# A change to a kernel

A Trainium2 kernel in Tile for eight cores. Each change is traced through the code before it is run; then its result is given, and at the end why.

## The kernel

This version passes the check below.

~~~python
import math
from contextlib import ExitStack
import numpy as np
import concourse.bass as bass
from concourse import mybir
BF = mybir.dt.bfloat16
F32 = mybir.dt.float32
I32 = mybir.dt.int32
ACT = mybir.ActivationFunctionType
ALU = mybir.AluOpType
AX = mybir.AxisListType
SCALE = 1.0 / math.sqrt(8.0)
EPS = 1e-5
LN_C = math.log(3.2 / math.sqrt(8.0))
NB = 2
SB = 3
MB = 1
FW = 264
def input_shard_spec():
    return {"L0_attn_x": ("core_a", None, None)}
def rope_table():
    inv = 1.0 / 10000.0 ** (np.arange(0, 8, 2, dtype=np.float32) / 8)
    fr = np.outer(np.arange(1024, dtype=np.float32), inv).astype(np.float32)
    emb = np.concatenate([fr, fr], -1).astype(np.float64)
    sin = np.sin(emb)
    sin[:, 0:4] *= -1.0
    t = np.concatenate([np.cos(emb), sin], -1).astype(np.float32)
    t = t.reshape(8, 128, 16).transpose(1, 0, 2)
    return np.ascontiguousarray(np.concatenate([t, t], 1).reshape(128, 256))
def kernel(tc, ins, outs):
    nc = tc.nc
    out = outs[0]
    x = ins["L0_attn_x"]
    tab = nc.inline_tensor(rope_table(), name="rope_tab")
    pid = nc.sync.partition_id()
    quarter = pid % 4
    with (
        tc.sbuf_pool(name="cst", bufs=1) as cp,
        tc.sbuf_pool(name="wrk", bufs=2) as wp,
        tc.psum_pool(name="psc", bufs=SB) as psc,
        tc.psum_pool(name="pacc", bufs=1) as pacc,
        tc.psum_pool(name="pm", bufs=MB) as pm,
        ExitStack() as stack,
    ):
        order = stack.enter_context(tc.manual_schedule(engines={mybir.EngineType.PE, mybir.EngineType.Activation}))
        nc.scalar.preload_act_table_set("natural_log_exp_and_others")
        xk = cp.tile([128, 8, 256], BF, name="xk")
        cs = cp.tile([128, 8, 16], F32, name="cs")
        def load_x(i):
            off = ((quarter + i) % 4) * 256 if i else quarter * 256
            nc.sync.dma_start(out=xk[:, 2 * i : 2 * i + 2, :], in_=x[0, bass.ds(off, 256), :].rearrange("(t p) f -> p t f", p=128))
        wkv = cp.tile([128, 256], BF, name="wkv")
        wq = cp.tile([128, 2, 256], BF, name="wq")
        nc.scalar.dma_start(out=wkv[0:64, :], in_=ins["L0_attn_Wk"][:, :])
        load_x(0)
        nc.scalar.dma_start(out=wq[:], in_=ins["L0_attn_Wq"].rearrange("(c p) f -> p c f", p=128))
        nc.sync.dma_start(out=cs[:].rearrange("p t f -> p (t f)"), in_=tab[:, bass.ds(quarter * 32, 128)])
        nc.scalar.dma_start(out=wkv[64:128, :], in_=ins["L0_attn_Wv"][:, :])
        for i in range(1, 4):
            load_x(i)
        wz = cp.tile([128, 512], BF, name="wz")
        nc.vector.memset(wz[:], 0.0)
        ones = cp.tile([128, 128], BF, name="ones")
        nc.vector.memset(ones[:], 1.0)
        idb = cp.tile([128, 128], BF, name="idb")
        nc.gpsimd.memset(idb[:], 0.0)
        nc.gpsimd.affine_select(
            out=idb[:], in_=idb[:], compare_op=ALU.not_equal, fill=1.0, base=0, pattern=[[-1, 128]], channel_multiplier=1
        )
        epst = cp.tile([128, 1], F32, name="epst")
        nc.vector.memset(epst[:], EPS)
        tiny = cp.tile([128, 1], F32, name="tiny")
        nc.vector.memset(tiny[:], 1e-12)
        Kp = cp.tile([128, 8, 2, 4, 32], BF, name="Kp")
        Qp = cp.tile([128, 2, 4, 2, 4, 32], BF, name="Qp")
        Va = cp.tile([128, 8, 8, 32], BF, name="Va")
        nc.vector.memset(Kp[:].rearrange("p a b c d -> p (a b c d)"), 0.0)
        nc.vector.memset(Kp[:, :, :, :, 8:9].rearrange("p a b c d -> p (a b c) d"), -1.0)
        nc.vector.memset(Qp[:, 0].rearrange("p b c d e -> p (b c d e)"), 0.0)
        def warm(n, cols=512):
            w = pacc.tile([128, 512], F32, name="warm", tag="acc")
            for _ in range(n):
                nc.tensor.matmul(w[:, 0:cols], lhsT=wz[:, 0:128], rhs=wz[:, 0:cols], start=True, stop=True)
        WT = cp.tile([128, 2, 384], BF, name="WT")
        ws = cp.tile([128, 384], F32, name="ws")
        wj = cp.tile([64, 256], F32, name="wj")
        wsq = cp.tile([64, 1], F32, name="wsq")
        bm = cp.tile([64, 8], F32, name="bm")
        bmw = cp.tile([64, 8], BF, name="bmw")
        kss = cp.tile([128, 8], F32, name="kss")
        stats = cp.tile([128, 8, 6], F32, name="stats")
        mv = cp.tile([128, 8, 2], F32, name="mv")
        lnv = cp.tile([128, 8, 1], F32, name="lnv")
        rstd = cp.tile([128, 8, 1], F32, name="rstd")
        negm = cp.tile([128, 8, 1], F32, name="negm")
        csr = cp.tile([128, 8, 16], F32, name="csr")
        def ln_stats(i):
            nc.vector.bn_stats(stats[:, i, :], xk[:, i])
            nc.vector.bn_aggr(mv[:, i, :], stats[:, i, :])
        def ln_finish(a, b):
            nc.scalar.activation(lnv[:, a:b, :], mv[:, a:b, 1:2], ACT.Ln, bias=epst[:])
            nc.scalar.activation(rstd[:, a:b, :], lnv[:, a:b, :], ACT.Exp, scale=-0.5)
            nc.vector.tensor_scalar(negm[:, a:b, :], mv[:, a:b, 0:1], -1.0, None, ALU.mult)
            nc.vector.tensor_tensor(csr[:, a:b, :], cs[:, a:b, :], rstd[:, a:b, :].broadcast_to([128, b - a, 16]), ALU.mult)
        xT = cp.tile([128, 8, 2, 128], BF, name="xT")
        def x_transpose(i0, n, eng):
            pt = psc.tile([128, n, 2, 128], BF, name="pt", tag="sc")
            for k in range(n):
                for ic in range(2):
                    nc.tensor.transpose(pt[:, k, ic, :], xk[:, i0 + k, ic * 128 : ic * 128 + 128], idb[:])
            o = xT[:, i0 : i0 + n].rearrange("p a b c -> p (a b c)")
            i = pt[:].rearrange("p a b c -> p (a b c)")
            if eng == "s":
                nc.scalar.copy(o, i)
            else:
                nc.vector.tensor_copy(o, i)
        def rope(eng, dst, src, c, n, tmp):
            shape = list(src.shape)
            cc = c[:, :, 0:8].unsqueeze(2).broadcast_to(shape)
            lo = c[:, :, 8:12].unsqueeze(2).broadcast_to(shape[:3] + [4])
            hi = c[:, :, 12:16].unsqueeze(2).broadcast_to(shape[:3] + [4])
            eng.tensor_tensor(tmp[0], src, cc, ALU.mult)
            eng.tensor_tensor(tmp[1][:, :, :, 0:4], src[:, :, :, 4:8], lo, ALU.mult)
            eng.tensor_tensor(tmp[1][:, :, :, 4:8], src[:, :, :, 0:4], hi, ALU.mult)
            eng.tensor_tensor(dst, tmp[0], tmp[1], ALU.add)
        KT = cp.tile([128, 8, 2, 128], BF, name="KT")
        own = {}
        def own_project(t, parts):
            po = psc.tile([128, NB, 512], F32, name="po", tag="sc")
            kq = cp.tile([128, 384], F32, name=f"kq{t}")
            own[t] = kq
            for ic in range(2):
                nc.tensor.matmul(po[:, 0, 0:384], lhsT=xT[:, t, ic, :], rhs=WT[:, ic, :], start=ic == 0, stop=ic == 1)
            return [
                lambda c0=c0, c1=c1: nc.vector.scalar_tensor_tensor(
                    kq[:, c0:c1], ws[:, c0:c1], negm[:, t, :], po[:, 0, c0:c1], ALU.mult, ALU.add
                )
                for c0, c1 in parts
            ]
        def k_rope(eng, k0, n, src):
            tk = wp.tile([128, 2, n, 8, 8], F32, name=f"tk{n}")
            rope(
                eng, Kp[:, k0 : k0 + n].rearrange("p k h g s -> p k (h g) s")[:, :, :, 0:8], src, csr[:, k0 : k0 + n, :], n, [tk[:, 0], tk[:, 1]]
            )
        def k_trans(k0, n, eng):
            pt = pm.tile([128, n, 2, 128], BF, name="ptk", tag="m")
            for k in range(n):
                for h in range(2):
                    nc.tensor.transpose(pt[:, k, h, :], Kp[:, k0 + k, h].rearrange("p g s -> p (g s)"), idb[:])
            o, i = KT[:, k0 : k0 + n].rearrange("p k h t -> p (k h t)"), pt[:].rearrange("p k h t -> p (k h t)")
            if eng == "v":
                nc.vector.tensor_copy(o, i)
            else:
                nc.scalar.copy(o, i)
        def v_scale(eng, k, src):
            eng.tensor_scalar(Va[:, k, :, 0:8], src.rearrange("p (h d) -> p h d", d=8), rstd[:, k, :], None, ALU.mult)
        def k_pair(k0):
            pk = pm.tile([128, 2, 128], F32, name="pk", tag="m")
            kc = wp.tile([128, 2, 128], F32, name="kc")
            for k in range(2):
                for ic in range(2):
                    nc.tensor.matmul(pk[:, k, :], lhsT=xT[:, k0 + k, ic, :], rhs=WT[:, ic, 0:128], start=ic == 0, stop=ic == 1)
            for k in range(2):
                nc.vector.scalar_tensor_tensor(kc[:, k, :], ws[:, 0:128], negm[:, k0 + k, :], pk[:, k, :], ALU.mult, ALU.add)
            k_rope(nc.vector, k0, 2, kc[:, :, 0:64].rearrange("p k (g d) -> p k g d", d=8))
            for k in range(2):
                v_scale(nc.gpsimd, k0 + k, kc[:, k, 64:128])
        QT = [[cp.tile([128, 4, 128], BF, name=f"QT{t}{h}") for h in range(2)] for t in range(2)]
        sbias = cp.tile([128, 2, 1], F32, name="sbias")
        def q_part(t, h0, nh):
            n = nh * 4
            src = own[t][:, 128 + h0 * 128 : 128 + (h0 + nh) * 128]
            qd = Qp[:, t, :, h0 : h0 + nh].rearrange("p r h g s -> p (h g) r s")
            sq = wp.tile([128, n * 4, 8], F32, name=f"sq{n}")
            s3 = src.rearrange("p (h d) -> p h d", d=8)
            nc.vector.tensor_tensor(sq[:], s3, s3, ALU.mult)
            q2 = wp.tile([128, n * 4], F32, name=f"q2{n}")
            nc.vector.tensor_reduce(q2[:], sq[:], AX.X, ALU.add)
            pr = wp.tile([128, n, 4], F32, name=f"pr{n}")
            nc.vector.tensor_tensor(
                pr[:], q2[:].rearrange("p (j r) -> p j r", r=4), kss[:, h0 * 4 : h0 * 4 + n].unsqueeze(2).broadcast_to([128, n, 4]), ALU.mult
            )
            lnp = wp.tile([128, n, 4], F32, name=f"lnp{n}")
            nc.scalar.activation(lnp[:], pr[:], ACT.Ln, bias=tiny[:])
            nc.scalar.activation(qd[:, :, :, 8], lnp[:], ACT.Exp, bias=sbias[:, t, :], scale=0.5)
            tq = wp.tile([128, 2, n, 4, 8], F32, name=f"tq{n}")
            c = csr[:, t : t + 1, :].broadcast_to([128, n, 16])
            rope(nc.vector, qd[:, :, :, 0:8], src.rearrange("p (j r d) -> p j r d", r=4, d=8), c, n, [tq[:, 0], tq[:, 1]])
        def q_trans(t, h, eng):
            pt = pm.tile([128, 4, 128], BF, name="ptq", tag="m")
            for r in range(4):
                nc.tensor.transpose(pt[:, r, :], Qp[:, t, r, h].rearrange("p g s -> p (g s)"), idb[:])
            if eng == "v":
                nc.vector.tensor_copy(QT[t][h][:], pt[:])
            else:
                nc.vector.tensor_copy(QT[t][h][:, 0:2], pt[:, 0:2])
                nc.scalar.copy(QT[t][h][:, 2:4], pt[:, 2:4])
        warm(9)
        nc.scalar.activation(wj[:], wkv[0:64, :], ACT.Square, accum_out=wsq[:])
        nc.vector.tensor_reduce(bm[:], idb[0:64, 0:64].rearrange("p (g d) -> p g d", d=8), AX.X, ALU.add)
        nc.vector.tensor_scalar(bmw[:], bm[:], wsq[:], None, ALU.mult)
        ln_stats(0)
        x_transpose(0, 1, "s")
        pw = psc.tile([128, 2, 384], BF, name="pw", tag="sc")
        def wq_transpose(oc):
            for ic in range(2):
                nc.tensor.transpose(pw[:, ic, 128 + oc * 128 : 256 + oc * 128], wq[:, oc, ic * 128 : ic * 128 + 128], idb[:])
        wq_transpose(0)
        for ic in range(2):
            nc.tensor.transpose(pw[:, ic, 0:128], wkv[:, ic * 128 : ic * 128 + 128], idb[:])
        nc.vector.tensor_copy(WT[:, :, 0:256], pw[:, :, 0:256])
        wq_transpose(1)
        nc.scalar.copy(WT[:, :, 256:384], pw[:, :, 256:384])
        ln_finish(0, 1)
        nc.vector.tensor_scalar(sbias[:, 0, :], lnv[:, 0, :], -0.5, LN_C, ALU.mult, ALU.add)
        pws = pm.tile([128, 512], F32, name="pws", tag="m")
        nc.tensor.matmul(pws[:, 384:392], lhsT=ones[0:64, :], rhs=bmw[:], start=True, stop=True)
        for c0, c1 in ((0, 256), (256, 384)):
            for ic in range(2):
                nc.tensor.matmul(pws[:, c0:c1], lhsT=ones[:], rhs=WT[:, ic, c0:c1], start=ic == 0, stop=ic == 1)
            nc.vector.tensor_copy(ws[:, c0:c1], pws[:, c0:c1])
        nc.vector.tensor_copy(kss[:], pws[:, 384:392])
        first = own_project(0, ((0, 128), (128, 256), (256, 384)))
        first[1]()
        first[0]()
        k_rope(nc.gpsimd, 0, 1, own[0][:, 0:64].rearrange("p (k g d) -> p k g d", k=1, d=8))
        q_part(0, 0, 1)
        x_transpose(1, 1, "v")
        x_transpose(2, 2, "s")
        k_trans(0, 1, "s")
        q_trans(0, 0, "both")
        first[2]()
        nc.gpsimd.memset(Va[:].rearrange("p a b c -> p (a b c)"), 0.0)
        nc.gpsimd.memset(Va[:, :, :, 8:9].rearrange("p a b d -> p (a b) d"), 1.0)
        v_scale(nc.gpsimd, 0, own[0][:, 64:128])
        nc.gpsimd.memset(Qp[:, 1].rearrange("p b c d e -> p (b c d e)"), 0.0)
        fin = [cp.tile([128, 256], BF, name="fin0"), cp.tile([128, FW], BF, name="fin1")]
        nc.gpsimd.memset(fin[1][:, 256:FW], 0.0)
        wo = cp.tile([128, 2, 256], BF, name="wo")
        rw = cp.tile([128, 2, 8], BF, name="rw")
        wg = cp.tile([128, 8, 2, 128], BF, name="wg")
        wu = cp.tile([128, 8, 2, 128], BF, name="wu")
        wd = cp.tile([128, 8, 256], BF, name="wd")
        sg = cp.tile([128, 2, 256], BF, name="sg")
        su = cp.tile([128, 2, 256], BF, name="su")
        sd = cp.tile([128, 2, 256], BF, name="sd")
        def ffn_loads():
            for w, src in (
                (rw[:], ins["L0_ffn_router_w"].rearrange("(c p) e -> p c e", p=128)),
                (wo[:], ins["L0_attn_Wo"].rearrange("(c p) f -> p c f", p=128)),
                (sg[:], ins["L0_ffn_shared_gate"].rearrange("(p c) f -> p c f", c=2)),
                (su[:], ins["L0_ffn_shared_up"].rearrange("(p c) f -> p c f", c=2)),
                (wg[:], ins["L0_ffn_w_gate"].rearrange("e (p c) f -> p e c f", c=2)),
                (wu[:], ins["L0_ffn_w_up"].rearrange("e (p c) f -> p e c f", c=2)),
                (wd[:], ins["L0_ffn_w_down"].rearrange("e p f -> p e f")),
                (sd[:], ins["L0_ffn_shared_down"].rearrange("(c p) f -> p c f", p=128)),
            ):
                corner = w[0:1, 0, 0:1] if len(w.shape) == 3 else w[0:1, 0, 0, 0:1]
                nc.gpsimd.tensor_copy(corner, csr[0:1, 0, 0:1])
                nc.gpsimd.dma_start(out=w, in_=src)
        wsr = cp.tile([128, 8], F32, name="wsr")
        res = cp.tile([128, 2, 256], F32, name="res")
        xn = cp.tile([128, 2, 256], BF, name="xn")
        xnT = cp.tile([128, 2, 256], BF, name="xnT")
        comb = cp.tile([128, 2, 8], BF, name="comb")
        hT = cp.tile([128, 10, 256], BF, name="hT")
        def ffn_prep():
            for t in range(2):
                nc.vector.tensor_scalar(xn[:, t, :], xk[:, t, :], negm[:, t, :], rstd[:, t, :], ALU.add, ALU.mult)
            pt = pm.tile([128, 2, 2, 128], BF, name="ptx", tag="m")
            for ic in range(2):
                for t in range(2):
                    nc.tensor.transpose(pt[:, ic, t, :], xn[:, t].rearrange("p (f c) -> p c f", c=2)[:, ic, :], idb[:])
            nc.vector.tensor_copy(xnT[:].rearrange("p a b -> p (a b)"), pt[:].rearrange("p a b c -> p (a b c)"))
        def router():
            pr = pm.tile([128, 3, 8], F32, name="prt", tag="m")
            for ic in range(2):
                nc.tensor.matmul(pr[:, 2, :], lhsT=ones[:], rhs=rw[:, ic, :], start=ic == 0, stop=ic == 1)
            for t in range(2):
                for ic in range(2):
                    nc.tensor.matmul(pr[:, t, :], lhsT=xT[:, t, ic, :], rhs=rw[:, ic, :], start=ic == 0, stop=ic == 1)
            nc.vector.tensor_copy(wsr[:], pr[:, 2, :])
            for t in range(2):
                lg = wp.tile([128, 8], F32, name="lg")
                nc.vector.scalar_tensor_tensor(lg[:], wsr[:], negm[:, t, :], pr[:, t, :], ALU.mult, ALU.add)
                nc.vector.tensor_scalar(lg[:], lg[:], rstd[:, t, :], None, ALU.mult)
                m8 = wp.tile([128, 8], F32, name="m8")
                nc.vector.max(m8[:], lg[:])
                nm = wp.tile([128, 1], F32, name="nm")
                nc.vector.tensor_scalar(nm[:], m8[:, 0:1], -1.0, None, ALU.mult)
                pe = wp.tile([128, 8], F32, name="pe")
                nc.scalar.activation(pe[:], lg[:], ACT.Exp, bias=nm[:])
                sm = wp.tile([128, 1], F32, name="sm")
                nc.vector.tensor_reduce(sm[:], pe[:], AX.X, ALU.add)
                rs = wp.tile([128, 1], F32, name="rs")
                nc.vector.reciprocal(rs[:], sm[:])
                mk = wp.tile([128, 8], F32, name="mk")
                nc.vector.tensor_scalar(mk[:], lg[:], m8[:, 1:2], 0.5, ALU.is_ge, ALU.mult)
                nc.vector.scalar_tensor_tensor(comb[:, t, :], pe[:], rs[:], mk[:], ALU.mult, ALU.mult)
        def ffn_block(b):
            pg = pm.tile([128, 2, 256], F32, name="pg", tag="m")
            for n, (w, s) in enumerate(((wg, sg), (wu, su))):
                for ic in range(2):
                    l = w[:, b, ic, :] if b < 8 else s[:, ic, (b - 8) * 128 : (b - 8) * 128 + 128]
                    nc.tensor.matmul(pg[:, n, :], lhsT=l, rhs=xnT[:, ic, :], start=ic == 0, stop=ic == 1)
            th = wp.tile([128, 256], F32, name="th")
            nc.scalar.activation(th[:], pg[:, 0, :], ACT.Tanh, scale=0.5)
            a = wp.tile([128, 256], F32, name="ag")
            nc.vector.scalar_tensor_tensor(a[:], th[:], 1.0, pg[:, 0, :], ALU.add, ALU.mult)
            if b >= 8:
                nc.vector.scalar_tensor_tensor(hT[:, b, :], a[:], 0.5, pg[:, 1, :], ALU.mult, ALU.mult)
                return
            h = wp.tile([128, 256], F32, name="hh")
            nc.vector.tensor_tensor(h[:], a[:], pg[:, 1, :], ALU.mult)
            hs[b] = h
        hs = {}
        def ffn_comb(b):
            h = hs.pop(b)
            pc = pm.tile([128, 256], F32, name="pc", tag="m")
            for t in range(2):
                nc.tensor.matmul(pc[:, t * 128 : t * 128 + 128], lhsT=comb[:, t, b : b + 1].broadcast_to([128, 128]), rhs=idb[:], start=True, stop=True)
            nc.vector.tensor_tensor(hT[:, b, :], h[:], pc[:], ALU.mult)
        def ffn_down(t):
            py = pm.tile([128, 256], F32, name="py", tag="m")
            for b in range(10):
                w = wd[:, b, :] if b < 8 else sd[:, b - 8, :]
                nc.tensor.matmul(py[:], lhsT=hT[:, b, t * 128 : t * 128 + 128], rhs=w, start=b == 0, stop=b == 9)
            nc.vector.tensor_tensor(res[:, t, :], py[:], xk[:, t, :], ALU.add)
        WoT = cp.tile([128, 2, 256], BF, name="WoT")
        def wo_prep():
            pt = pm.tile([128, 2, 2, 128], BF, name="ptw", tag="m")
            for fc in range(2):
                for oc in range(2):
                    nc.tensor.transpose(pt[:, fc, oc, :], wo[:, oc, fc * 128 : fc * 128 + 128], idb[:])
            nc.vector.tensor_copy(WoT[:].rearrange("p a b -> p (a b)"), pt[:].rearrange("p a b c -> p (a b c)"))
        units = [(0, 0), (0, 1), (1, 0), (1, 1)]
        items = [(u, kt, g) for u in range(4) for kt in range(8) for g in range(4)]
        aT = cp.tile([128, 2, 2, 128], BF, name="aT")
        good = cp.tile([128, 4, 16], BF, name="good")
        state = {}
        def finish_a(u, acc, last):
            ab = wp.tile([128, 4, 128], BF, name="ab")
            f = acc[:].rearrange("p (r q) -> p r q", r=4)
            if last:
                nc.vector.tensor_copy(ab[:, 0:2], f[:, 0:2])
                nc.scalar.copy(ab[:, 2:4], f[:, 2:4])
            else:
                nc.vector.tensor_copy(ab[:], f)
            state[u] = ab
        def finish_b(u, check):
            ab = state[u]
            pt = pm.tile([128, 4, 4, 32], BF, name="pta", tag="m")
            for r in range(4):
                nc.tensor.transpose(pt[:, r].rearrange("p g s -> p (g s)"), ab[:, r, :], idb[:])
            sums = wp.tile([128, 4, 4], F32, name="sums")
            nc.vector.tensor_copy(sums[:], pt[:, :, :, 8])
            rd = wp.tile([128, 4, 4], F32, name="rd")
            nc.vector.reciprocal(rd[:], sums[:])
            at = wp.tile([128, 4, 4, 8], BF, name="at")
            nc.vector.tensor_tensor(
                at[:].rearrange("p g r d -> p r g d"), pt[:, :, :, 0:8], rd[:].unsqueeze(3).broadcast_to([128, 4, 4, 8]), ALU.mult
            )
            state[u] = at
            if check:
                low = wp.tile([128, 16], F32, name="low")
                sf = sums[:].rearrange("p a b -> p (a b)")
                nc.gpsimd.tensor_scalar(low[:], sf, 1e-30, None, ALU.is_ge)
                high = wp.tile([128, 16], F32, name="high")
                nc.gpsimd.tensor_scalar(high[:], sf, 1e30, None, ALU.is_le)
                nc.gpsimd.tensor_tensor(good[:, u, :], low[:], high[:], ALU.mult)
        def finish_c(u):
            t, h = units[u]
            p2 = pm.tile([128, 128], BF, name="pta2", tag="m")
            nc.tensor.transpose(p2[:], state.pop(u)[:].rearrange("p g r d -> p (g r d)"), idb[:])
            nc.vector.tensor_copy(aT[:, t, h, :], p2[:])
        def flag():
            pf = pm.tile([128, 64], F32, name="pf", tag="m")
            nc.tensor.matmul(pf[:], lhsT=ones[:], rhs=good[:].rearrange("p a b -> p (a b)"), start=True, stop=True)
            gm = wp.tile([128, 1], F32, name="gm")
            nc.vector.tensor_reduce(gm[:], pf[:], AX.X, ALU.min)
            nc.vector.tensor_scalar(fin[1][:, 256:257], gm[:], 127.5, None, ALU.is_lt)
        def project(t):
            po = pm.tile([128, 256], F32, name="pop", tag="m")
            for h in range(2):
                nc.tensor.matmul(po[:], lhsT=aT[:, t, h, :], rhs=WoT[:, h, :], start=h == 0, stop=h == 1)
            nc.vector.tensor_tensor(fin[t][:, 0:256], po[:], res[:, t, :], ALU.add)
        def send(t, every):
            with tc.collective(replica_groups=[list(range(8))], shared_outs=[every[:]], sems=1) as cc:
                (recv,) = cc.sems
                inc = cc.remote_dma_broadcast_einops(every[:], fin[t][:], remote_sem=recv, repeat="R p f -> S p R f")
                cc.wait_inc(recv, inc, acquire=[every[:]])
            o = out[:, :, :].flatten().rearrange("(r t p f) -> t p r f", t=2, p=128, f=256)[t]
            for b in range(2):
                (nc.sync if b == 0 else nc.scalar).dma_start(out=o[:, 4 * b : 4 * b + 4], in_=every[:, 4 * b : 4 * b + 4, 0:256])
        def attention(extra):
            acc = {}
            pbuf = {}
            def chunk(c):
                its = items[c * NB : c * NB + NB]
                n = len(its)
                s = psc.tile([128, NB, 512], F32, name="s", tag="sc")
                for i, (u, kt, g) in enumerate(its):
                    t, h = units[u]
                    nc.tensor.matmul(
                        s[:, i, :],
                        lhsT=KT[32 * g : 32 * g + 32, kt, h, :],
                        rhs=QT[t][h][32 * g : 32 * g + 32].rearrange("p r q -> p (r q)"),
                        start=True,
                        stop=True,
                    )
                p = wp.tile([128, NB, 512], BF, name="pexp", bufs=6)
                nc.scalar.activation(p[:, 0:n].rearrange("p a b -> p (a b)"), s[:, 0:n].rearrange("p a b -> p (a b)"), ACT.Exp, scale=SCALE)
                for i, it in enumerate(its):
                    pbuf[it] = (p, i)
            def pv(m):
                u, kt = divmod(m, 8)
                t, h = units[u]
                if kt == 0:
                    acc[u] = pacc.tile([128, 512], F32, name="acc", tag="acc")
                for g in range(4):
                    p, i = pbuf.pop((u, kt, g))
                    nc.tensor.matmul(
                        acc[u][32 * g : 32 * g + 32, :], lhsT=Va[:, kt, 4 * h + g, :], rhs=p[:, i, :], start=kt == 0, stop=kt == 7, tile_position=(0, 32 * g)
                    )
                if kt == 7:
                    finish_a(u, acc.pop(u), u == 3)
            for m in range(32):
                for i, pos in enumerate("ab"):
                    chunk(2 * m + i)
                    for f in extra.get((m, pos), ()):
                        f()
                if m:
                    pv(m - 1)
            pv(31)
        every = [cp.tile([128, 8, 256], BF, name="every0"), cp.tile([128, 8, FW], BF, name="every1")]
        extra = {}
        def add(m, pos, *fs):
            extra.setdefault((m, pos), []).extend(fs)
        def tile1():
            for f in own_project(1, ((0, 384),)):
                f()
            k_rope(nc.vector, 1, 1, own[1][:, 0:64].rearrange("p (k g d) -> p k g d", k=1, d=8))
            v_scale(nc.gpsimd, 1, own[1][:, 64:128])
        def stats1():
            ln_stats(1)
            ln_finish(1, 2)
            nc.vector.tensor_scalar(sbias[:, 1, :], lnv[:, 1, :], -0.5, LN_C, ALU.mult, ALU.add)
        def rest_stats():
            for i in range(2, 8):
                ln_stats(i)
            ln_finish(2, 8)
        add(0, "a", stats1, tile1, ffn_loads)
        add(0, "b", rest_stats, lambda: k_trans(1, 1, "v"))
        add(1, "a", lambda: k_pair(2), lambda: x_transpose(4, 2, "v"))
        add(1, "b", lambda: k_trans(2, 2, "v"), lambda: x_transpose(6, 2, "v"))
        add(2, "a", lambda: k_pair(4), lambda: q_part(0, 1, 1))
        add(3, "a", lambda: k_trans(4, 2, "v"))
        add(3, "b", lambda: k_pair(6), lambda: q_part(1, 0, 2))
        add(4, "b", lambda: k_trans(6, 2, "v"))
        add(5, "a", lambda: q_trans(0, 1, "v"))
        add(5, "b", ffn_prep)
        add(6, "a", wo_prep)
        add(6, "b", router)
        for i in range(2):
            add(7 + i, "b", lambda i=i: ffn_block(8 + i))
        for b in range(8):
            add(9 + 2 * b, "b", lambda b=b: ffn_block(b))
            add(10 + 2 * b, "b", lambda b=b: ffn_comb(b))
        add(11, "a", lambda: finish_b(0, True))
        add(13, "a", lambda: finish_c(0), lambda: q_trans(1, 0, "v"))
        add(15, "a", lambda: q_trans(1, 1, "v"))
        add(19, "a", lambda: finish_b(1, True))
        add(21, "a", lambda: finish_c(1))
        add(26, "a", lambda: finish_b(2, True))
        add(26, "b", lambda: ffn_down(0))
        add(27, "a", lambda: finish_c(2))
        add(27, "b", lambda: ffn_down(1))
        add(28, "b", lambda: project(0), lambda: send(0, every[0]))
        attention(extra)
        finish_b(3, True)
        finish_c(3)
        project(1)
        flag()
        send(1, every[1])
        stack.close()
        bad = cp.tile([1, 1], I32, name="bad")
        nc.vector.tensor_reduce(bad[:], every[1][0:1, :, 256:257], AX.XY, ALU.max)
        redo = nc.values_load(bad[0:1, 0:1], min_val=0, max_val=1)
        with tc.If(redo > 0):
            for t in range(2):
                for h in range(2):
                    for g in range(4):
                        for r in range(4):
                            s = psc.tile([128, NB, 512], F32, name="smax", tag="sc")
                            for n in range(2):
                                nc.tensor.matmul(
                                    s[:, n, :],
                                    lhsT=QT[t][h][32 * g : 32 * g + 8, r, :],
                                    rhs=KT[32 * g : 32 * g + 8, 4 * n : 4 * n + 4, h, :],
                                    start=True,
                                    stop=True,
                                )
                            nc.vector.tensor_reduce(Qp[:, t, r, h, g, 8:9], s[:, 0:2].rearrange("p a b -> p (a b)"), AX.X, ALU.max)
                for h in range(2):
                    q_trans(t, h, "v")
            redo_extra = {}
            for u in range(3):
                redo_extra[8 * u + 9, "b"] = [lambda u=u: (finish_b(u, False), finish_c(u))]
            attention(redo_extra)
            finish_b(3, False)
            finish_c(3)
            for t in range(2):
                project(t)
                send(t, every[t])
~~~

## The check

Each version is built for the chip and then run in the instruction-level simulator with its race detector on. The run must end, and the outputs must be finite and agree with the reference within bounds. A version can fail by a data race, a semaphore race, a deadlock, NaN or inf, wrong values, a read of memory that it has not written, or a refusal by the build. The simulator fills memory that was never written with NaN and refuses most reads of bytes that still belong to an earlier tile. Tile gives a tile its slot at its first write; tiles of one tag take their slots in the order in which the code first writes them, while other ready work may be reordered; a deadlock over slots is found when the kernel is built.

## Change 1, to the kernel above

~~~diff
--- before.py
+++ after.py
@@ -42,7 +42,7 @@
         tc.psum_pool(name="pm", bufs=MB) as pm,
         ExitStack() as stack,
     ):
-        order = stack.enter_context(tc.manual_schedule(engines={mybir.EngineType.PE, mybir.EngineType.Activation}))
+        order = stack.enter_context(tc.manual_schedule())
         nc.scalar.preload_act_table_set("natural_log_exp_and_others")
         xk = cp.tile([128, 8, 256], BF, name="xk")
         cs = cp.tile([128, 8, 16], F32, name="cs")
@@ -55,9 +55,28 @@
         load_x(0)
         nc.scalar.dma_start(out=wq[:], in_=ins["L0_attn_Wq"].rearrange("(c p) f -> p c f", p=128))
         nc.sync.dma_start(out=cs[:].rearrange("p t f -> p (t f)"), in_=tab[:, bass.ds(quarter * 32, 128)])
-        nc.scalar.dma_start(out=wkv[64:128, :], in_=ins["L0_attn_Wv"][:, :])
+        nc.sync.dma_start(out=wkv[64:128, :], in_=ins["L0_attn_Wv"][:, :])
         for i in range(1, 4):
             load_x(i)
+        wo = cp.tile([128, 2, 256], BF, name="wo")
+        rw = cp.tile([128, 2, 8], BF, name="rw")
+        wg = cp.tile([128, 8, 2, 128], BF, name="wg")
+        wu = cp.tile([128, 8, 2, 128], BF, name="wu")
+        wd = cp.tile([128, 8, 256], BF, name="wd")
+        sg = cp.tile([128, 2, 256], BF, name="sg")
+        su = cp.tile([128, 2, 256], BF, name="su")
+        sd = cp.tile([128, 2, 256], BF, name="sd")
+        for w, src in (
+            (rw, ins["L0_ffn_router_w"].rearrange("(c p) e -> p c e", p=128)),
+            (wo, ins["L0_attn_Wo"].rearrange("(c p) f -> p c f", p=128)),
+            (sg, ins["L0_ffn_shared_gate"].rearrange("(p c) f -> p c f", c=2)),
+            (su, ins["L0_ffn_shared_up"].rearrange("(p c) f -> p c f", c=2)),
+            (wg, ins["L0_ffn_w_gate"].rearrange("e (p c) f -> p e c f", c=2)),
+            (wu, ins["L0_ffn_w_up"].rearrange("e (p c) f -> p e c f", c=2)),
+            (wd, ins["L0_ffn_w_down"].rearrange("e p f -> p e f")),
+            (sd, ins["L0_ffn_shared_down"].rearrange("(c p) f -> p c f", p=128)),
+        ):
+            nc.sync.dma_start(out=w[:], in_=src)
         wz = cp.tile([128, 512], BF, name="wz")
         nc.vector.memset(wz[:], 0.0)
         ones = cp.tile([128, 128], BF, name="ones")
@@ -97,11 +116,15 @@
         def ln_stats(i):
             nc.vector.bn_stats(stats[:, i, :], xk[:, i])
             nc.vector.bn_aggr(mv[:, i, :], stats[:, i, :])
-        def ln_finish(a, b):
+        def ln_log(a, b):
+            nc.vector.tensor_scalar(negm[:, a:b, :], mv[:, a:b, 0:1], -1.0, None, ALU.mult)
             nc.scalar.activation(lnv[:, a:b, :], mv[:, a:b, 1:2], ACT.Ln, bias=epst[:])
+        def ln_exp(a, b):
             nc.scalar.activation(rstd[:, a:b, :], lnv[:, a:b, :], ACT.Exp, scale=-0.5)
-            nc.vector.tensor_scalar(negm[:, a:b, :], mv[:, a:b, 0:1], -1.0, None, ALU.mult)
+            if a < 2:
+                nc.vector.tensor_scalar(sbias[:, a, :], lnv[:, a, :], -0.5, LN_C, ALU.mult, ALU.add)
             nc.vector.tensor_tensor(csr[:, a:b, :], cs[:, a:b, :], rstd[:, a:b, :].broadcast_to([128, b - a, 16]), ALU.mult)
+        sbias = cp.tile([128, 2, 1], F32, name="sbias")
         xT = cp.tile([128, 8, 2, 128], BF, name="xT")
         def x_transpose(i0, n, eng):
             pt = psc.tile([128, n, 2, 128], BF, name="pt", tag="sc")
@@ -124,19 +147,15 @@
             eng.tensor_tensor(tmp[1][:, :, :, 4:8], src[:, :, :, 0:4], hi, ALU.mult)
             eng.tensor_tensor(dst, tmp[0], tmp[1], ALU.add)
         KT = cp.tile([128, 8, 2, 128], BF, name="KT")
-        own = {}
-        def own_project(t, parts):
-            po = psc.tile([128, NB, 512], F32, name="po", tag="sc")
-            kq = cp.tile([128, 384], F32, name=f"kq{t}")
-            own[t] = kq
+        own, own_ps = {}, {}
+        def own_project(t, c0, c1):
+            if t not in own:
+                own_ps[t] = psc.tile([128, NB, 512], F32, name="po", tag="sc")
+                own[t] = cp.tile([128, 384], F32, name=f"kq{t}")
             for ic in range(2):
-                nc.tensor.matmul(po[:, 0, 0:384], lhsT=xT[:, t, ic, :], rhs=WT[:, ic, :], start=ic == 0, stop=ic == 1)
-            return [
-                lambda c0=c0, c1=c1: nc.vector.scalar_tensor_tensor(
-                    kq[:, c0:c1], ws[:, c0:c1], negm[:, t, :], po[:, 0, c0:c1], ALU.mult, ALU.add
-                )
-                for c0, c1 in parts
-            ]
+                nc.tensor.matmul(own_ps[t][:, 0, c0:c1], lhsT=xT[:, t, ic, :], rhs=WT[:, ic, c0:c1], start=ic == 0, stop=ic == 1)
+        def own_center(t, c0, c1):
+            nc.vector.scalar_tensor_tensor(own[t][:, c0:c1], ws[:, c0:c1], negm[:, t, :], own_ps[t][:, 0, c0:c1], ALU.mult, ALU.add)
         def k_rope(eng, k0, n, src):
             tk = wp.tile([128, 2, n, 8, 8], F32, name=f"tk{n}")
             rope(
@@ -154,38 +173,45 @@
                 nc.scalar.copy(o, i)
         def v_scale(eng, k, src):
             eng.tensor_scalar(Va[:, k, :, 0:8], src.rearrange("p (h d) -> p h d", d=8), rstd[:, k, :], None, ALU.mult)
+        pair = {}
         def k_pair(k0):
             pk = pm.tile([128, 2, 128], F32, name="pk", tag="m")
             kc = wp.tile([128, 2, 128], F32, name="kc")
             for k in range(2):
                 for ic in range(2):
-                    nc.tensor.matmul(pk[:, k, :], lhsT=xT[:, k0 + k, ic, :], rhs=WT[:, ic, 0:128], start=ic == 0, stop=ic == 1)
+                    nc.tensor.matmul(pk[:, k, :], lhsT=xT[:, k0 + k, ic, :], rhs=WT[:, ic, 256:384], start=ic == 0, stop=ic == 1)
             for k in range(2):
-                nc.vector.scalar_tensor_tensor(kc[:, k, :], ws[:, 0:128], negm[:, k0 + k, :], pk[:, k, :], ALU.mult, ALU.add)
+                nc.vector.scalar_tensor_tensor(kc[:, k, :], ws[:, 256:384], negm[:, k0 + k, :], pk[:, k, :], ALU.mult, ALU.add)
+            pair[k0] = kc
+        def k_pair_rope(k0):
+            kc = pair[k0]
             k_rope(nc.vector, k0, 2, kc[:, :, 0:64].rearrange("p k (g d) -> p k g d", d=8))
             for k in range(2):
                 v_scale(nc.gpsimd, k0 + k, kc[:, k, 64:128])
         QT = [[cp.tile([128, 4, 128], BF, name=f"QT{t}{h}") for h in range(2)] for t in range(2)]
-        sbias = cp.tile([128, 2, 1], F32, name="sbias")
-        def q_part(t, h0, nh):
-            n = nh * 4
-            src = own[t][:, 128 + h0 * 128 : 128 + (h0 + nh) * 128]
-            qd = Qp[:, t, :, h0 : h0 + nh].rearrange("p r h g s -> p (h g) r s")
-            sq = wp.tile([128, n * 4, 8], F32, name=f"sq{n}")
-            s3 = src.rearrange("p (h d) -> p h d", d=8)
+        lnp = {}
+        def q_src(t, h):
+            return own[t][:, (1 - h) * 128 : (2 - h) * 128]
+        def q_log(t, h):
+            sq = wp.tile([128, 16, 8], F32, name="sq")
+            s3 = q_src(t, h).rearrange("p (h d) -> p h d", d=8)
             nc.vector.tensor_tensor(sq[:], s3, s3, ALU.mult)
-            q2 = wp.tile([128, n * 4], F32, name=f"q2{n}")
+            q2 = wp.tile([128, 16], F32, name="q2")
             nc.vector.tensor_reduce(q2[:], sq[:], AX.X, ALU.add)
-            pr = wp.tile([128, n, 4], F32, name=f"pr{n}")
+            pr = wp.tile([128, 4, 4], F32, name="pr")
             nc.vector.tensor_tensor(
-                pr[:], q2[:].rearrange("p (j r) -> p j r", r=4), kss[:, h0 * 4 : h0 * 4 + n].unsqueeze(2).broadcast_to([128, n, 4]), ALU.mult
+                pr[:], q2[:].rearrange("p (j r) -> p j r", r=4), kss[:, h * 4 : h * 4 + 4].unsqueeze(2).broadcast_to([128, 4, 4]), ALU.mult
             )
-            lnp = wp.tile([128, n, 4], F32, name=f"lnp{n}")
-            nc.scalar.activation(lnp[:], pr[:], ACT.Ln, bias=tiny[:])
-            nc.scalar.activation(qd[:, :, :, 8], lnp[:], ACT.Exp, bias=sbias[:, t, :], scale=0.5)
-            tq = wp.tile([128, 2, n, 4, 8], F32, name=f"tq{n}")
-            c = csr[:, t : t + 1, :].broadcast_to([128, n, 16])
-            rope(nc.vector, qd[:, :, :, 0:8], src.rearrange("p (j r d) -> p j r d", r=4, d=8), c, n, [tq[:, 0], tq[:, 1]])
+            lnp[t, h] = wp.tile([128, 4, 4], F32, name="lnp", bufs=4)
+            nc.scalar.activation(lnp[t, h][:], pr[:], ACT.Ln, bias=tiny[:])
+        def q_dst(t, h):
+            return Qp[:, t, :, h].rearrange("p r g s -> p g r s")
+        def q_exp(t, h):
+            nc.scalar.activation(q_dst(t, h)[:, :, :, 8], lnp[t, h][:], ACT.Exp, bias=sbias[:, t, :], scale=0.5)
+        def q_rope(t, h):
+            tq = wp.tile([128, 2, 4, 4, 8], F32, name="tq")
+            c = csr[:, t : t + 1, :].broadcast_to([128, 4, 16])
+            rope(nc.vector, q_dst(t, h)[:, :, :, 0:8], q_src(t, h).rearrange("p (j r d) -> p j r d", r=4, d=8), c, 4, [tq[:, 0], tq[:, 1]])
         def q_trans(t, h, eng):
             pt = pm.tile([128, 4, 128], BF, name="ptq", tag="m")
             for r in range(4):
@@ -195,69 +221,59 @@
             else:
                 nc.vector.tensor_copy(QT[t][h][:, 0:2], pt[:, 0:2])
                 nc.scalar.copy(QT[t][h][:, 2:4], pt[:, 2:4])
-        warm(9)
+        Q1, Q0, K, V = (0, 128), (128, 256), (256, 320), (320, 384)
+        warm(6)
         nc.scalar.activation(wj[:], wkv[0:64, :], ACT.Square, accum_out=wsq[:])
         nc.vector.tensor_reduce(bm[:], idb[0:64, 0:64].rearrange("p (g d) -> p g d", d=8), AX.X, ALU.add)
         nc.vector.tensor_scalar(bmw[:], bm[:], wsq[:], None, ALU.mult)
-        ln_stats(0)
-        x_transpose(0, 1, "s")
         pw = psc.tile([128, 2, 384], BF, name="pw", tag="sc")
         def wq_transpose(oc):
             for ic in range(2):
-                nc.tensor.transpose(pw[:, ic, 128 + oc * 128 : 256 + oc * 128], wq[:, oc, ic * 128 : ic * 128 + 128], idb[:])
+                nc.tensor.transpose(pw[:, ic, 128 - oc * 128 : 256 - oc * 128], wq[:, oc, ic * 128 : ic * 128 + 128], idb[:])
+        for ic in range(2):
+            nc.tensor.transpose(pw[:, ic, 256:320], wkv[0:64, ic * 128 : ic * 128 + 128], idb[0:64, 0:64])
         wq_transpose(0)
-        for ic in range(2):
-            nc.tensor.transpose(pw[:, ic, 0:128], wkv[:, ic * 128 : ic * 128 + 128], idb[:])
-        nc.vector.tensor_copy(WT[:, :, 0:256], pw[:, :, 0:256])
-        wq_transpose(1)
-        nc.scalar.copy(WT[:, :, 256:384], pw[:, :, 256:384])
-        ln_finish(0, 1)
-        nc.vector.tensor_scalar(sbias[:, 0, :], lnv[:, 0, :], -0.5, LN_C, ALU.mult, ALU.add)
+        nc.vector.tensor_copy(WT[:, :, 128:320], pw[:, :, 128:320])
+        warm(2, 256)
         pws = pm.tile([128, 512], F32, name="pws", tag="m")
-        nc.tensor.matmul(pws[:, 384:392], lhsT=ones[0:64, :], rhs=bmw[:], start=True, stop=True)
-        for c0, c1 in ((0, 256), (256, 384)):
+        def w_sums(c0, c1):
             for ic in range(2):
                 nc.tensor.matmul(pws[:, c0:c1], lhsT=ones[:], rhs=WT[:, ic, c0:c1], start=ic == 0, stop=ic == 1)
-            nc.vector.tensor_copy(ws[:, c0:c1], pws[:, c0:c1])
+        nc.tensor.matmul(pws[:, 384:392], lhsT=ones[0:64, :], rhs=bmw[:], start=True, stop=True)
+        x_transpose(0, 1, "s")
+        w_sums(128, 320)
+        ln_stats(0)
+        ln_log(0, 1)
+        ln_exp(0, 1)
+        nc.vector.tensor_copy(ws[:, 128:320], pws[:, 128:320])
         nc.vector.tensor_copy(kss[:], pws[:, 384:392])
-        first = own_project(0, ((0, 128), (128, 256), (256, 384)))
-        first[1]()
-        first[0]()
-        k_rope(nc.gpsimd, 0, 1, own[0][:, 0:64].rearrange("p (k g d) -> p k g d", k=1, d=8))
-        q_part(0, 0, 1)
-        x_transpose(1, 1, "v")
-        x_transpose(2, 2, "s")
-        k_trans(0, 1, "s")
-        q_trans(0, 0, "both")
-        first[2]()
+        own_project(0, 128, 320)
+        wq_transpose(1)
+        for ic in range(2):
+            nc.tensor.transpose(pw[:, ic, 320:384], wkv[64:128, ic * 128 : ic * 128 + 128], idb[64:128, 64:128])
+        own_center(0, *K)
+        k_rope(nc.gpsimd, 0, 1, own[0][:, 256:320].rearrange("p (k g d) -> p k g d", k=1, d=8))
+        own_center(0, *Q0)
+        q_log(0, 0)
+        q_exp(0, 0)
+        q_rope(0, 0)
+        nc.scalar.copy(WT[:, :, 0:128], pw[:, :, 0:128])
+        nc.scalar.copy(WT[:, :, 320:384], pw[:, :, 320:384])
+        x_transpose(1, 1, "s")
+        warm(4, 256)
+        pkq = pm.tile([128, 6, 128], BF, name="pkq", tag="m")
+        for h in range(2):
+            nc.tensor.transpose(pkq[:, h, :], Kp[:, 0, h].rearrange("p g s -> p (g s)"), idb[:])
+        for r in range(4):
+            nc.tensor.transpose(pkq[:, 2 + r, :], Qp[:, 0, r, 0].rearrange("p g s -> p (g s)"), idb[:])
+        nc.scalar.copy(KT[:, 0], pkq[:, 0:2])
+        nc.vector.tensor_copy(QT[0][0][:, 0:2], pkq[:, 2:4])
+        nc.scalar.copy(QT[0][0][:, 2:4], pkq[:, 4:6])
         nc.gpsimd.memset(Va[:].rearrange("p a b c -> p (a b c)"), 0.0)
         nc.gpsimd.memset(Va[:, :, :, 8:9].rearrange("p a b d -> p (a b) d"), 1.0)
-        v_scale(nc.gpsimd, 0, own[0][:, 64:128])
         nc.gpsimd.memset(Qp[:, 1].rearrange("p b c d e -> p (b c d e)"), 0.0)
         fin = [cp.tile([128, 256], BF, name="fin0"), cp.tile([128, FW], BF, name="fin1")]
         nc.gpsimd.memset(fin[1][:, 256:FW], 0.0)
-        wo = cp.tile([128, 2, 256], BF, name="wo")
-        rw = cp.tile([128, 2, 8], BF, name="rw")
-        wg = cp.tile([128, 8, 2, 128], BF, name="wg")
-        wu = cp.tile([128, 8, 2, 128], BF, name="wu")
-        wd = cp.tile([128, 8, 256], BF, name="wd")
-        sg = cp.tile([128, 2, 256], BF, name="sg")
-        su = cp.tile([128, 2, 256], BF, name="su")
-        sd = cp.tile([128, 2, 256], BF, name="sd")
-        def ffn_loads():
-            for w, src in (
-                (rw[:], ins["L0_ffn_router_w"].rearrange("(c p) e -> p c e", p=128)),
-                (wo[:], ins["L0_attn_Wo"].rearrange("(c p) f -> p c f", p=128)),
-                (sg[:], ins["L0_ffn_shared_gate"].rearrange("(p c) f -> p c f", c=2)),
-                (su[:], ins["L0_ffn_shared_up"].rearrange("(p c) f -> p c f", c=2)),
-                (wg[:], ins["L0_ffn_w_gate"].rearrange("e (p c) f -> p e c f", c=2)),
-                (wu[:], ins["L0_ffn_w_up"].rearrange("e (p c) f -> p e c f", c=2)),
-                (wd[:], ins["L0_ffn_w_down"].rearrange("e p f -> p e f")),
-                (sd[:], ins["L0_ffn_shared_down"].rearrange("(c p) f -> p c f", p=128)),
-            ):
-                corner = w[0:1, 0, 0:1] if len(w.shape) == 3 else w[0:1, 0, 0, 0:1]
-                nc.gpsimd.tensor_copy(corner, csr[0:1, 0, 0:1])
-                nc.gpsimd.dma_start(out=w, in_=src)
         wsr = cp.tile([128, 8], F32, name="wsr")
         res = cp.tile([128, 2, 256], F32, name="res")
         xn = cp.tile([128, 2, 256], BF, name="xn")
@@ -436,46 +452,57 @@
         extra = {}
         def add(m, pos, *fs):
             extra.setdefault((m, pos), []).extend(fs)
+        def rest_of_weights():
+            pr = pm.tile([128, 512], F32, name="pws2", tag="m")
+            for c0, c1 in ((0, 128), (320, 384)):
+                for ic in range(2):
+                    nc.tensor.matmul(pr[:, c0:c1], lhsT=ones[:], rhs=WT[:, ic, c0:c1], start=ic == 0, stop=ic == 1)
+            nc.vector.tensor_copy(ws[:, 320:384], pr[:, 320:384])
+            nc.vector.tensor_copy(ws[:, 0:128], pr[:, 0:128])
+            own_project(0, 0, 128)
+            own_project(0, 320, 384)
+            own_center(0, *V)
+            v_scale(nc.gpsimd, 0, own[0][:, 320:384])
         def tile1():
-            for f in own_project(1, ((0, 384),)):
-                f()
-            k_rope(nc.vector, 1, 1, own[1][:, 0:64].rearrange("p (k g d) -> p k g d", k=1, d=8))
-            v_scale(nc.gpsimd, 1, own[1][:, 64:128])
-        def stats1():
-            ln_stats(1)
-            ln_finish(1, 2)
-            nc.vector.tensor_scalar(sbias[:, 1, :], lnv[:, 1, :], -0.5, LN_C, ALU.mult, ALU.add)
-        def rest_stats():
-            for i in range(2, 8):
-                ln_stats(i)
-            ln_finish(2, 8)
-        add(0, "a", stats1, tile1, ffn_loads)
-        add(0, "b", rest_stats, lambda: k_trans(1, 1, "v"))
-        add(1, "a", lambda: k_pair(2), lambda: x_transpose(4, 2, "v"))
-        add(1, "b", lambda: k_trans(2, 2, "v"), lambda: x_transpose(6, 2, "v"))
-        add(2, "a", lambda: k_pair(4), lambda: q_part(0, 1, 1))
-        add(3, "a", lambda: k_trans(4, 2, "v"))
-        add(3, "b", lambda: k_pair(6), lambda: q_part(1, 0, 2))
-        add(4, "b", lambda: k_trans(6, 2, "v"))
-        add(5, "a", lambda: q_trans(0, 1, "v"))
+            own_project(1, 0, 384)
+            own_center(1, 256, 384)
+            k_rope(nc.vector, 1, 1, own[1][:, 256:320].rearrange("p (k g d) -> p k g d", k=1, d=8))
+            v_scale(nc.gpsimd, 1, own[1][:, 320:384])
+        def each(f, *args):
+            return [lambda a=a: f(*a) for a in args]
+        ln_stats(1)
+        ln_log(1, 2)
+        ln_exp(1, 2)
+        add(0, "a", rest_of_weights, tile1)
+        add(0, "b", *each(k_trans, (1, 1, "v")), *each(own_center, (0, 0, 128), (1, 0, 256)), *each(x_transpose, (2, 2, "v")))
+        add(0, "b", *each(ln_stats, (2,), (3,)), *each(ln_log, (2, 4)), *each(k_pair, (2,)))
+        add(1, "a", *each(ln_exp, (2, 4)), *each(k_pair_rope, (2,)), *each(x_transpose, (4, 2, "v")))
+        add(1, "b", *each(k_trans, (2, 2, "v")), *each(ln_stats, (4,), (5,)), *each(ln_log, (4, 6)), *each(k_pair, (4,)))
+        add(2, "a", *each(ln_exp, (4, 6)), *each(k_pair_rope, (4,)), *each(x_transpose, (6, 2, "v")))
+        add(2, "b", *each(k_trans, (4, 2, "v")), *each(ln_stats, (6,), (7,)), *each(ln_log, (6, 8)))
+        add(3, "a", *each(ln_exp, (6, 8)), *each(k_pair, (6,)), *each(k_pair_rope, (6,)))
+        add(3, "b", *each(q_log, (0, 1)))
+        add(4, "a", *each(k_trans, (6, 2, "v")), *each(q_exp, (0, 1)), *each(q_rope, (0, 1)))
+        add(4, "b", *each(q_log, (1, 0)), *each(q_log, (1, 1)))
+        add(5, "a", *each(q_trans, (0, 1, "v")), *each(q_exp, (1, 0), (1, 1)))
         add(5, "b", ffn_prep)
         add(6, "a", wo_prep)
         add(6, "b", router)
         for i in range(2):
-            add(7 + i, "b", lambda i=i: ffn_block(8 + i))
+            add(7 + i, "b", *each(ffn_block, (8 + i,)))
         for b in range(8):
-            add(9 + 2 * b, "b", lambda b=b: ffn_block(b))
-            add(10 + 2 * b, "b", lambda b=b: ffn_comb(b))
-        add(11, "a", lambda: finish_b(0, True))
-        add(13, "a", lambda: finish_c(0), lambda: q_trans(1, 0, "v"))
-        add(15, "a", lambda: q_trans(1, 1, "v"))
-        add(19, "a", lambda: finish_b(1, True))
-        add(21, "a", lambda: finish_c(1))
-        add(26, "a", lambda: finish_b(2, True))
-        add(26, "b", lambda: ffn_down(0))
-        add(27, "a", lambda: finish_c(2))
-        add(27, "b", lambda: ffn_down(1))
-        add(28, "b", lambda: project(0), lambda: send(0, every[0]))
+            add(9 + 2 * b, "b", *each(ffn_block, (b,)))
+            add(10 + 2 * b, "b", *each(ffn_comb, (b,)))
+        add(11, "a", *each(q_rope, (1, 0), (1, 1)), *each(finish_b, (0, True)))
+        add(13, "a", *each(finish_c, (0,)), *each(q_trans, (1, 0, "v")))
+        add(15, "a", *each(q_trans, (1, 1, "v")))
+        add(19, "a", *each(finish_b, (1, True)))
+        add(21, "a", *each(finish_c, (1,)))
+        add(26, "a", *each(finish_b, (2, True)))
+        add(26, "b", *each(ffn_down, (0,)))
+        add(27, "a", *each(finish_c, (2,)))
+        add(27, "b", *each(ffn_down, (1,)))
+        add(28, "b", *each(project, (0,)), *each(send, (0, every[0])))
         attention(extra)
         finish_b(3, True)
         finish_c(3)
~~~

### Trace

1. Hunks in order.
   - `tc.manual_schedule()` drops the engine set.
   - The Wv load moves from `nc.scalar` to `nc.sync`. All eight FFN loads move from gpsimd (with corner copies) to sync, at the start.
   - `ln_finish` splits into `ln_log` and `ln_exp`, and the latter also writes `sbias`.
   - `own_project` now takes a column range and keeps `own_ps[t]` (tag "sc") alive. `own_center` reads it.
   - WT and `ws` columns become Q1 0:128, Q0 128:256, K 256:320, V 320:384.
   - `k_pair` splits off `k_pair_rope`. `q_part` splits into `q_log`, `q_exp` and `q_rope`, with `lnp` at bufs=4.
   - The prologue is reordered, with 64-row transposes into `pw` and one `pkq` tile (tag "m").
   - The extras table is rewritten.

2. Schedule argument. Does full program order on every engine make a cycle? The printed lines do not define the default; the plain reading is that all engines follow code order. Each data edge then points backward in the code, so only slots held by a tile with a later access, or the collectives, can close a cycle. Steps 3, 4 and 11 take those.

3. Tag "sc", three slots of two banks each. First writes come in this order: `pw`, `pt`(0), `po`0, `pt`(1), `s`0, `po`1, `s`1, `pt`(2,2).
   - `po`0 is held until `own_center(0, 0, 128)` in (0,"b").
   - `pt`(1) takes the slot of `pt`(0) or of `pw`. The last readers of those, scalar copies, stand before it.
   - `s`0 takes the other.
   - `po`1 needs a slot while `po`0 is live. `pt`(1) was read by `nc.scalar.copy` before `s`0's exp, so its slot is free.
   - `s`1 needs `s`0's slot. The exp of chunk 0 precedes everything in (0,"a").
   - Before `pt`(2,2), `each(own_center, (0, 0, 128), (1, 0, 256))` releases both `po` tiles.
   A strict rotation of slots would put `po`1 on `po`0's slot and lock, because vector's `own_center(1, 256, 384)` precedes the release. Slots come from a free pool at first write, so that reading does not apply. No cycle.

4. Tag "m", one slot. `pws` is last read by `nc.vector.tensor_copy(kss[:], ...)`, and the next "m" tile is `pkq`, later. `pkq` is read by three copies before `pws2`. `pws2` is read by two vector copies before `ptk`. Each `pk` is read inside `k_pair`, and only `kc` in SBUF outlives it. No "m" tile is left waiting for a later one. `warm` tiles have no reader and share "acc" with `acc[0]`, first written in pv(0), after all of them.

5. PSUM columns and written bits. In `po`0, columns 128:320 are finished before `own_project(0, 0, 128)` starts with start=True. That start clears bits over the bank, not data. The group 0:128 closes before 320:384 starts, so no open partial sum is lost, and `own_center(0,0,128)` later reads intact data. `pws` and `pws2` also run each group to its end before the next. `pws2` is read only at 0:128 and 320:384, both written. `own_project(1, 0, 384)` writes all that is read.

6. The 64-row transposes. Input `wkv[64:128, ...]` and `idb[64:128, 64:128]` both start at partition 64, and that block of the identity is itself an identity. The output is 128 partitions by 64 bf16 columns at byte 640 of a row, even and word-aligned. Could two row tiles write the `pw` bank at once? The Trainium skill's PSUM page warns that different row tiles may collide in one bank. The rows 0:64 transposes are followed by full-row `wq_transpose(0)`, and the rows 64:128 ones come behind full-row `wq_transpose(1)`. The two half tiles are never neighbours, and between them the tensor engine's `w_sums(128, 320)` waits for vector's copy of `pw[:, :, 128:320]` into WT, which itself waits for the rows 0:64 transposes, so those are complete before the rows 64:128 ones. `pw` is 2·384·2 = 1536 bytes, one bank; `pkq` is 6·128·2 = 1536 bytes, one bank.

7. Column map. `128 - oc * 128` puts oc=0 in 128:256 and oc=1 in 0:128. `q_src(t, h)` gives 128:256 for h=0 and 0:128 for h=1, which agrees. Wk rows give 256:320 and Wv rows 320:384. `k_pair` takes 256:384, so `kc` 0:64 is K and 64:128 is V. In the prologue `ws[:, 128:320]` covers K and Q0. `ws[:, 320:384]` and `ws[:, 0:128]` are written in `rest_of_weights`, ahead of tile1's `own_center(1, 256, 384)` and every k_pair. The first scalar copies of WT 0:128 and 320:384 precede it too.

8. Statistics and keys. `ln_exp(0,1)` writes `rstd`, `sbias` and `csr` before `q_exp(0,0)` and the ropes; `sbias` is now created above the first call. `ln_stats(1)`, `ln_log(1,2)` and `ln_exp(1,2)` run before `attention`.
   - Pair 2: transpose, stats, `ln_log(2,4)` and `k_pair` in (0,"b"), exp and rope in (1,"a"), `k_trans` in (1,"b"), first used by chunk 4 at m=2.
   - Pair 4: `x_transpose` in (1,"a"), `k_pair` (1,"b"), rope (2,"a"), `k_trans` (2,"b"), used at m=4.
   - Pair 6: `x_transpose` (2,"a"), `k_pair` and rope (3,"a"), `k_trans` (4,"a"), used at m=6.
   - kt=1: `k_trans` in (0,"b"), used at m=1.
   V: `v_scale` of tiles 0 and 1 comes in (0,"a"), behind both Va memsets on gpsimd; pv(0) is at m=1, so it reads finished rows. Each later tile's `v_scale` sits next to its key rope.

9. Queries. For (0,0), `q_log`, `q_exp` and `q_rope` all precede `pkq`. For (0,1): log at (3,"b"), after `own_center(0,0,128)`; exp and rope at (4,"a"); transpose at (5,"a"); used at m=8. For t=1: logs (4,"b"), exps (5,"a"), ropes (11,"a"), transposes (13,"a") and (15,"a"), used at m=16 and m=24. Four `lnp` tiles meet four slots. Qp[:,1] is zeroed on gpsimd before `q_exp(1,0)`, and its transposes come after both writers. `q_dst` yields [128,4,4,32] as g, r, s, matching the kss factor per g. `kc` has two slots and at most two live tiles.

10. FFN loads on HWDGE. Would one of them cast? The DMA page allows casts only from GpSimd. x, Wk, Wq and Wv already go to BF tiles from sync and scalar without a cast. The dtype of the FFN inputs is not printed, so a float32 one would be refused at the build. One drawing function for all inputs makes that unlikely, but no line closes it. Shapes: `wg` moves 128 partitions of 8 contiguous runs of 512 bytes, far below 65,535 descriptors. All tiles are whole and written before `ffn_prep`, `wo_prep` and `router`; `ffn_prep` and `router` also read tile 0 and 1 statistics already written.

11. Collectives under full order. `send(0)` stands at (28,"b") on every core alike, with the send before the wait, so a gpsimd or scalar stall there waits only on peers' earlier work. `finish_b(3, True)` on gpsimd comes after and feeds only `send(1)`. The redo branch is behind `stack.close()` and uses the unchanged Qp, KT and QT layouts; `res`, WoT and `fin` persist.

12. Weighing. No ordering or layout fault was found. The riskiest access is `po`1's first write while `po`0 is live, closed by the scalar copy that releases `pt`(1) before it and by slots being taken from a free pool. What remains open is the default of `manual_schedule()` with the collectives inside (a deadlock if it goes badly) and the FFN input dtype on sync queues. The forecast is a pass.

Verdict before the run: it passes the check (chance of passing: 82 in 100).

### Result

The version passed the check.

## Why change 1 passed

A near version read memory that it had not written, or went out of bounds:

~~~text
concourse.bass_interp.WorkerFailure: Worker process crashed during simulation: 1 (exit code 1), 2 (exit code 1), 3 (exit code 1), 4 (exit code 1), 5 (exit code 1), 6 (exit code 1), 7 (exit code 1), 8 (exit code 1)
Worker 1 raised RuntimeError: Attempt to read data for sbuf tensor ws_162 (id: 27) accessed memory that's partially uninitialized
(The other workers' errors are in this exception's `raised`, and on stderr.)
~~~

From that version to this one:

~~~diff
--- before.py
+++ after.py
@@ -474,5 +474,5 @@
         ln_log(1, 2)
         ln_exp(1, 2)
-        add(0, "a", tile1, rest_of_weights)
+        add(0, "a", rest_of_weights, tile1)
         add(0, "b", *each(k_trans, (1, 1, "v")), *each(own_center, (0, 0, 128), (1, 0, 256)), *each(x_transpose, (2, 2, "v")))
         add(0, "b", *each(ln_stats, (2,), (3,)), *each(ln_log, (2, 4)), *each(k_pair, (2,)))
~~~

The fragile place is `ws`, which is now filled in two parts. The prologue copies only `ws[:, 128:320]` (K and Q0). Columns 320:384 (V) and 0:128 (Q1) are written by `rest_of_weights`, through `nc.vector.tensor_copy(ws[:, 320:384], pr[:, 320:384])` and its neighbour. `tile1` reads `ws[:, 256:384]` in `own_center(1, 256, 384)`, and the `k_pair` calls read the same range.

`add(0, "a", rest_of_weights, tile1)` traces the writer first. The near version had `tile1, rest_of_weights`: its `own_center` reached columns 320:384 while only 128:320 had been written. The message names `ws_162` as "partially uninitialized", which fits: 256:320 written, 320:384 not. The message names only the tensor, but this is the one read of those columns that the swapped order puts ahead of their writer.

The rule comes from the message and the language: dependencies are recorded from program order, so a read traced before its only writer waits for nothing. In the kernel before the change the prologue loop copied `ws` 0:256 and 256:384 before any projection was centred, so the order of the extras did not matter to `ws`.

The other reads that reach those columns, `own_center(0, *V)`, `own_center(0, 0, 128)` and `own_center(1, 0, 256)`, also come after the copies.

The trace in hindsight. The forecast was right. Step 7 decided it: it places the writes of `ws[:, 320:384]` and `ws[:, 0:128]` "ahead of tile1's `own_center(1, 256, 384)` and every k_pair", and the near version reversed the first of these; its `k_pair` calls still came after the writes. Step 12 ranked `po`1's slot as riskiest instead, and did not single out this order.

Steps 2, 3 and 12 rested on the unprinted default of `manual_schedule()` and on slots coming from a free pool; step 10 left the dtype of the FFN inputs open. The pass settles that the build finds no slot cycle and does not refuse the loads on sync. It settles nothing about the chip.

To carry over. When a tile once filled whole before use is filled in column ranges by separate helpers, list for every reader its full column range and check that each part's writer is traced earlier, including the order of callbacks within one `add` entry.
